# A change to a kernel

A Trainium2 kernel in raw Bass for eight cores. Each change is traced through the code before it is run; then its result is given, and at the end why.

## The inputs

From the reference program:

~~~python
kernel_name = 'mk_sandwich_d1_jaxref_2048_f36910'
def setup_inputs(seed: int = 0):
    np.random.seed(seed)
    _w = jnp.asarray
    def _L0_attn_setup():
        import jax, jax.numpy as jnp
        import numpy as np
        BATCH, SEQ, EMBED, STATE = (4, 2048, 2048, 16)
        key = jax.random.key(seed)
        ks = jax.random.split(key, 8)
        s = 0.02
        return {'x': jax.random.normal(ks[0], (BATCH, SEQ, EMBED), jnp.float32), 'proj_in_w': jax.random.normal(ks[1], (EMBED, EMBED), jnp.float32) * s, 'proj_in_b': jnp.zeros((EMBED,), jnp.float32), 'proj_out_w': jax.random.normal(ks[2], (EMBED, EMBED), jnp.float32) * s, 'proj_out_b': jnp.zeros((EMBED,), jnp.float32), 'A': jax.random.normal(ks[3], (EMBED, STATE), jnp.float32) * 0.01, 'B_w': jax.random.normal(ks[4], (STATE, EMBED), jnp.float32) * s, 'C_w': jax.random.normal(ks[5], (EMBED, STATE), jnp.float32) * s, 'D_param': jnp.ones((EMBED,), jnp.float32)}
    _L0_attn_in = _L0_attn_setup()
    def _L0_ffn_setup():
        import jax, jax.numpy as jnp
        import numpy as np
        HIDDEN = 2048
        INTER = 8192
        B, S = (4, 1024)
        def _qmatmul(x, w_int8, scale):
            y = jnp.einsum('bsh,ho->bso', x, w_int8.astype(x.dtype))
            return y * scale
        key = jax.random.key(seed)
        ks = jax.random.split(key, 7)
        x = jax.random.normal(ks[0], (B, S, HIDDEN), dtype=jnp.float32)
        w_gate = jax.random.randint(ks[1], (HIDDEN, INTER), -128, 128, dtype=jnp.int32).astype(jnp.int8)
        w_up = jax.random.randint(ks[2], (HIDDEN, INTER), -128, 128, dtype=jnp.int32).astype(jnp.int8)
        w_down = jax.random.randint(ks[3], (INTER, HIDDEN), -128, 128, dtype=jnp.int32).astype(jnp.int8)
        s_gate = jax.random.uniform(ks[4], (INTER,), dtype=jnp.float32) * 0.02 + 0.001
        s_up = jax.random.uniform(ks[5], (INTER,), dtype=jnp.float32) * 0.02 + 0.001
        s_down = jax.random.uniform(ks[6], (HIDDEN,), dtype=jnp.float32) * 0.02 + 0.001
        return {'x': x, 'w_gate': w_gate, 'w_up': w_up, 'w_down': w_down, 's_gate': s_gate, 's_up': s_up, 's_down': s_down}
    _L0_ffn_in = _L0_ffn_setup()
    _d = {
        "L0_attn_x": _L0_attn_in["x"],
        "L0_attn_proj_in_w": _L0_attn_in["proj_in_w"],
        "L0_attn_proj_in_b": _L0_attn_in["proj_in_b"],
        "L0_attn_proj_out_w": _L0_attn_in["proj_out_w"],
        "L0_attn_proj_out_b": _L0_attn_in["proj_out_b"],
        "L0_attn_A": _L0_attn_in["A"],
        "L0_attn_B_w": _L0_attn_in["B_w"],
        "L0_attn_C_w": _L0_attn_in["C_w"],
        "L0_attn_D_param": _L0_attn_in["D_param"],
        "L0_ffn_w_gate": _L0_ffn_in["w_gate"],
        "L0_ffn_w_up": _L0_ffn_in["w_up"],
        "L0_ffn_w_down": _L0_ffn_in["w_down"],
        "L0_ffn_s_gate": _L0_ffn_in["s_gate"],
        "L0_ffn_s_up": _L0_ffn_in["s_up"],
        "L0_ffn_s_down": _L0_ffn_in["s_down"],
    }
    _x0 = _d["L0_attn_x"]
    _d["L0_attn_x"] = jax.random.normal(jax.random.fold_in(jax.random.key(seed), 1), (4, 2048, 2048), dtype=_x0.dtype)
    del _x0
    return _d
~~~

## The kernel

This version passes the check below. Parts that the changes do not touch are left out, as marked.

~~~python
import contextlib
import numpy as np
import ml_dtypes
import concourse.bass as bass
import concourse.mybir as mybir
from concourse.bass_utils import run_bass_kernel_spmd
F32 = mybir.dt.float32
BF16 = mybir.dt.bfloat16
I8 = mybir.dt.int8
U8 = mybir.dt.uint8
AF = mybir.ActivationFunctionType
ALU = mybir.AluOpType
D = 2048
DT = 16
TOUT = 1024
PAD = 64
T = PAD + TOUT
# ... lines 18 to 20 left out
IT = 64
EPS = 1e-5
# ... lines 23 to 32 left out
N_BW, N_CW, N_WO, N_FF = DT, DT + 1, DT + 2, DT + 12
NF = 4
QP = IT // 2
OP = DT // 2
CH = 8
# ... lines 38 to 44 stand in the diff
    early += [(t, w) for t in (4, 5, 6) for w in (0, 1)]
    early += [(t, 2) for t in range(4)]
    late = [(t, w) for t in range(4, DT) for w in ((2,) if t < 7 else (0, 1, 2))]
    return early, late
# ... lines 49 to 61 left out
def seven_units():
    units = []
    for c in range(QP // CH):
        for q in range(CH * c + (1 if c else NF), CH * c + CH + 1):
            if q < QP:
                units += [("g", q, 0), ("u", q, 0)]
        if c < QP // CH - 1:
            units += [("d", c, o) for o in range(OP)]
    return units
SU = seven_units()
NU = len(SU)
# ... lines 73 to 79 stand in the diff
INP_BANK.update({g: (0, 1, 2, 3, 6, 7)[i % 6] for i, g in enumerate(LATE)})
PACK_CAST = {k: k - 2 for k in range(2, 8)} | {k: k - 3 for k in range(9, 15)}
RG = {g: i for i, g in enumerate(read_groups())}
OUT = {g[1:]: i for i, g in enumerate([g for g in read_groups() if g[0] == "out"])}
# ... lines 84 to 88 left out
def build_program():
    nc = bass.Bass("TRN2", target_bir_lowering=False)
    d_xp = nc.dram_tensor("xpad", [128, DT * PAD], F32, kind="ExternalInput").ap()
    d_x = nc.dram_tensor("xT", [128, DT * TOUT], F32, kind="ExternalInput").ap()
# ... lines 93 to 99 left out
    d_wgu = nc.dram_tensor("wgu_q", [QP, 2, 128, 4096], I8, kind="ExternalInput").ap()
    d_wd = nc.dram_tensor("wd_q", [QP // CH, OP, 128, 4096], I8, kind="ExternalInput").ap()
# ... lines 102 to 104 left out
    d_out = nc.dram_tensor("out_xT", [128, DT * TOUT], F32, kind="ExternalOutput").ap()
    d_y = nc.dram_tensor("y_part", [OP, 128, 2048], F32, kind="Internal").ap()
# ... lines 107 to 109 left out
    pb = [es.enter_context(nc.psum_tensor(f"pb{i}", [128, 512], F32))
          for i in range(8)]
    def sem(name):
        return es.enter_context(nc.semaphore(name))
# ... lines 114 to 119 left out
    def REG(name, off, part, cols, dtype):
        return nc.alloc_sbuf_tensor_at(name, [part, cols], dtype,
                                       offset=arena_base + off).ap()
    O_X = 0
    O_XN = 65536
    O_F = O_XN + 34816
    O_PK = O_F + 34816
    O_TMP = O_PK + 24576
    O_RING = O_F + 65536
    O_CON = O_RING + R * 4096
    O_M1 = O_CON + 1792
    O_S = O_M1 + 4096
    XT = REG("XT", O_X, 128, DT * TOUT, F32)
    XN = REG("XN", O_XN, 128, DT * T, BF16)
    XP = REG("XP", O_F, 128, DT * T, BF16)
# ... lines 135 to 137 left out
    COLS = REG("COLS", O_CON, 128, 192, F32)
    AVGB = REG("AVGB", O_CON + 768, 128, 128, BF16)
    AVGF = REG("AVGF", O_CON + 1024, 128, 128, F32)
    EO = REG("EO", O_CON + 1536, 128, 128, BF16)
    M1 = REG("M1", O_M1, 128, TOUT, F32)
    SGC, SUC = COLS[:, 0:64], COLS[:, 64:128]
    SDC, BOUTC = COLS[:, 128:144], COLS[:, 144:160]
    DCOL, BINC = COLS[:, 160:176], COLS[:, 176:192]
# ... lines 146 to 165 left out
    VAR = REG("VAR", O_TMP + 4096, 128, 512, F32)
    FUS = REG("FUS", O_X, 128, 9 * 7 * 512, BF16)
    XF = REG("XF", O_F, 128, 5 * 8 * 512, BF16)
# ... lines 169 to 175 stand in the diff
        ((O_M1, O_M1 + 2048, O_S), (O_S + 2048, O_S + 4096, O_S + 6144)))]
    NSG = REG("NSG", O_CON + 1536, 128, 64, F32)
    NSD = BINC
    YS = REG("YS", O_M1, 128, 512, F32)
    YQ = REG("YQ", O_M1 + 2048, 128, 512, F32)
# ... lines 181 to 186 stand in the diff
        return XT[:, j * TOUT + c0:j * TOUT + c1]
    def XNj(j, c0, c1):
        return XN[:, j * T + c0:j * T + c1]
    def XPj(j, c0, c1):
        return XP[:, j * T + c0:j * T + c1]
# ... lines 192 to 197 left out
    def FU(q, f):
        c0 = ((q % 9) * 7 + f - 1) * 512
        return FUS[:, c0:c0 + 512]
    def XFORM(f, p):
# ... lines 202 to 205 left out
        c0 = ((4, 1, 3, 7, 6).index(f) * 8 + p) * 512
        return XF[:, c0:c0 + 512]
    def FRAW(q, i):
        return FR[:, (2 * q + i) * 512:(2 * q + i + 1) * 512]
    def GAP(g):
        return XNF[:, 1088 * g + 288:1088 * g + 800]
    def GQ(q, k):
        return GAP(4 * (q % 2) + k)
    def YQD(o, k):
        return GAP(4 * ((o + 1) % 2) + k)
    def YE(w, t):
# ... lines 217 to 224 stand in the diff
        return RING[:, (n % R) * 2048:(n % R + 1) * 2048]
    xpad3 = XPAD.rearrange("p (j c) -> p j c", j=DT)
    xn3 = XN.rearrange("p (j c) -> p j c", j=DT)
# ... lines 228 to 237 stand in the diff
    sig3 = SIGA.rearrange("p (j s) -> p j s", j=DT)
    sig83 = SIG8.rearrange("p (j s) -> p j s", j=DT)
    pkf4 = [p.rearrange("p (j o s) -> p j o s", j=8, o=NO) for p in PKF]
    NPAD = PAD - A0
    xpad_in, a_in, const_in, out_st = sem("xpad_in"), sem("a_in"), sem("const_in"), sem("out_st")
    x_in = [[sem(f"x_in{w}_{q}") for q in range(4)] for w in range(3)]
    ring_in = [sem(f"ring_in{i}") for i in range(R)]
    wx_in = [sem(f"wx_in{i}") for i in range(6)]
    sig_exp, sig_vec = sem("sig_exp"), sem("sig_vec")
    l1_cast, l1_sq, l1_stat = sem("l1_cast"), sem("l1_sq"), sem("l1_stat")
    l1_mean, l1_act, l1_var = sem("l1_mean"), sem("l1_act"), sem("l1_var")
    l1_pad, l1_sub, xn_vec = sem("l1_pad"), sem("l1_sub"), sem("xn_vec")
    inp_mm, xp_act = sem("inp_mm"), sem("xp_act")
    pow_done, pack_act = sem("pow_done"), sem("pack_act")
    z_mm, sp_act, dr_vec = sem("z_mm"), sem("sp_act"), sem("dr_vec")
    grp_mm, grp_out = sem("grp_mm"), sem("grp_out")
    tap_done, ss_mm, ss_act = sem("tap_done"), sem("ss_mm"), sem("ss_act")
    sq_act, st_mm = sem("sq_act"), sem("st_mm")
    ch_mean, ch_act, ch_var = sem("ch_mean"), sem("ch_act"), sem("ch_var")
    nrm_sub, nrm_mul, nrm_add = sem("nrm_sub"), sem("nrm_mul"), sem("nrm_add")
    q2_act, q2_mm, x2_sub, x2n_vec = sem("q2_act"), sem("q2_mm"), sem("x2_sub"), sem("x2n_vec")
    x1_st = sem("x1_st")
    neg_vec = sem("neg_vec")
    fl_mm, fl_gate, fl_fuse, fl_copy = sem("fl_mm"), sem("fl_gate"), sem("fl_fuse"), sem("fl_copy")
    xf_vec, fl_form = sem("xf_vec"), sem("fl_form")
    a_mm, b_mm, c_mm, d_mm = sem("a_mm"), sem("b_mm"), sem("c_mm"), sem("d_mm")
    n2_act, n23_act, s1_act, silu_act = sem("n2_act"), sem("n23_act"), sem("s1_act"), sem("silu_act")
    wsum_vec = sem("wsum_vec")
    c21_vec, d_vec, c12_vec = sem("c21_vec"), sem("d_vec"), sem("c12_vec")
    c11_vec, c22_vec = sem("c11_vec"), sem("c22_vec")
# ... lines 268 to 274 stand in the diff
        e.wait_ge(ring_in[n % R], 16 * (n // R + 1))
    def act_table(e, set_name):
        from concourse.hw_specs import get_activation_tables
        sid = list(get_activation_tables(nc.m.arch).keys()).index(set_name)
# ... lines 279 to 286 left out
    def wout_wait(e, t):
        if t < 8:
            ring_wait(e, N_WO + t)
        elif t < 14:
            e.wait_ge(wx_in[t - 8], 16)
        else:
            ring_wait(e, N_WO + t - 6)
    def sync_program(e):
        e.dma_start(out=XPAD, in_=d_xp).then_inc(xpad_in, 16)
        for w, (m0, m1) in enumerate(MAINW):
            if w == 1:
                ring_wait(e, 0)
            if w == 2:
                ring_wait(e, 2)
# ... lines 301 to 303 left out
        for w in range(2):
            for j0 in range(0, DT, 2):
                e.wait_ge(nrm_add, 16 * w + j0 + 2)
                e.dma_start(out=o_dr[:, j0:j0 + 2, 512 * w:512 * w + 512],
                            in_=x_sb[:, j0:j0 + 2, 512 * w:512 * w + 512]).then_inc(x1_st, 16)
        def part_in(c, o):
            s = (o + 1) % 2
            q = CH * c + 7 + o % 2
            e.wait_ge(y_st[s], 16 * (4 * c + o // 2))
            e.wait_ge(fuse_vec, 4 * (q - NF + 1))
            e.dma_start(out=gaps[:, 4 * s:4 * s + 4, 288:800], in_=y_dr[o]).then_inc(y_ld[s], 16)
        def part_out(c, o):
            s = (o + 1) % 2
            if c == 0:
                e.wait_ge(c22_vec, UI[("d", c, o)] + 1)
                e.wait_ge(c11_vec, UI[("d", c, o)] + 1)
                e.wait_ge(c12_vec, UI[("d", c, o)] + 1)
                e.wait_ge(c21_vec, UI[("d", c, o)] + 1)
            else:
                e.wait_ge(yadd_vec, 4 * (OP * (c - 1) + o + 1))
            e.dma_start(out=y_dr[o], in_=gaps[:, 4 * s:4 * s + 4, 288:800]).then_inc(y_st[s], 16)
        for c in range(QP // CH - 1):
            if c > 0:
                part_in(c, 0)
                part_in(c, 1)
            for o in range(OP):
# ... lines 330 to 337 stand in the diff
                e.wait_ge(y_st[1], 16 * 12)
                e.wait_ge(fuse_vec, 4 * (QP - 1 - NF))
# ... lines 340 to 352 stand in the diff
        def ring_load(n):
            dst = RT(n)[0:16, :] if n == N_CW else RT(n)
            e.dma_start(out=dst, in_=ring_src[n]).then_inc(ring_in[n % R], 16)
# ... lines 356 to 373 left out
        for t in list(range(8)) + [14, 15]:
            e.wait_ge(grp_mm, RG[("out", 1, t)] + 1)
            ring_load(N_WO + (t if t < 8 else t - 6) + R)
# ... lines 377 to 397 stand in the diff
            e.dma_start(out=dst, in_=src).then_inc(const_in, 16)
        act_table(e, "natural_log_exp_and_others")
        e.wait_ge(a_in, 16)
        e.activation(out=SIG8, in_=SIGA, func=AF.Exp, scale=-1.0).then_inc(sig_exp, 1)
        def ln1_squares(w):
            a1 = AW[w][1]
            m0, m1 = MAINW[w]
            if w == 0:
                e.wait_ge(xpad_in, 16)
                e.activation(out=xq3[:, :, A0:PAD], in_=xpad3[:, :, A0:PAD],
                             func=AF.Square).then_inc(l1_sq, 1)
            for j in range(DT):
                if j % 4 == 0:
                    e.wait_ge(x_in[w][j // 4], 16)
                e.activation(out=XPj(j, m0 + PAD, a1), in_=Xj(j, m0, m1),
                             func=AF.Square).then_inc(l1_sq, 1)
        def ln1_rstd(w):
# ... lines 415 to 419 left out
            e.activation(out=L1V[:, 0:n], in_=pb[bs][:, 0:n], func=AF.Square).then_inc(l1_act, 1)
            e.copy(out=M1[:, m0:m1], in_=pb[bs][:, m0 + PAD - a0:n]).then_inc(l1_mean, 1)
            e.wait_ge(l1_var, w + 1)
            e.activation(out=L1V[:, 0:n], in_=L1V[:, 0:n], func=AF.Ln).then_inc(l1_act, 1)
            e.wait_ge(l1_act, 3 * w + 2)
            e.activation(out=L1I[:, 0:n], in_=L1V[:, 0:n], func=AF.Exp, scale=-0.5).then_inc(l1_act, 1)
        def xp_evict(t, w):
            a0, a1 = AW[w]
            e.wait_ge(inp_mm, INP[(t, w)] + 1)
            e.activation(out=XPj(t, a0, a1), in_=pb[INP_BANK[(t, w)]][:, 0:a1 - a0],
                         func=AF.Identity, bias=BINC[:, t:t + 1]).then_inc(xp_act, 1)
# ... lines 431 to 449 left out
        for k, (t, w) in enumerate(LATE):
            xp_evict(t, w)
            if k + 1 in PACK_CAST:
                h, g = divmod(PACK_CAST[k + 1], NG)
                e.wait_ge(pow_done, pow_vec(g, h))
                e.copy(out=PK[:, (g * DT + 8 * h) * 128:(g * DT + 8 * h + 8) * 128],
                       in_=PKF[g % 2]).then_inc(pack_act, 1)
        for w, (a0, a1) in enumerate(AW):
# ... lines 458 to 464 left out
            e.activation(out=SPT[:, 0:n], in_=SPT[:, 0:n], func=AF.Exp, scale=-1.0).then_inc(sp_act, 1)
            e.wait_ge(sp_act, 3 * w + 2)
            e.activation(out=SPT[:, 0:n], in_=SPT[:, 0:n], func=AF.Ln, bias=1.0).then_inc(sp_act, 1)
        def state_copy(w):
            e.wait_ge(ss_mm, w + 1)
            e.copy(out=SST[w], in_=pb[6 + w][0:16, 0:512]).then_inc(ss_act, 1)
        def out_square(w, t):
# ... lines 472 to 475 left out
            e.activation(out=SQ[(n + 1) % 2], in_=YW(w, t), func=AF.Square).then_inc(sq_act, 1)
        def rstd(c, bs, mean_ap):
            if bs is not None:
                e.copy(out=MB, in_=pb[bs][:, 0:512]).then_inc(ch_mean, 1)
            e.activation(out=VAR, in_=mean_ap, func=AF.Square).then_inc(ch_act, 1)
            e.wait_ge(ch_var, c + 1)
            e.activation(out=VAR, in_=VAR, func=AF.Ln).then_inc(ch_act, 1)
            e.wait_ge(ch_act, 3 * c + 2)
            e.activation(out=INV, in_=VAR, func=AF.Exp, scale=-0.5).then_inc(ch_act, 1)
        def x1_square(w, j):
            k = 16 * w + j
            e.wait_ge(nrm_add, k + 1)
            if k >= 2:
                e.wait_ge(q2_mm, k - 1)
            e.activation(out=SQ[2 + j % 2], in_=XW(w, j), func=AF.Square).then_inc(q2_act, 1)
# ... lines 491 to 497 left out
        for t in range(2, DT):
            if t < 10:
                x1_square(0, 2 * t - 4)
            if t == 10:
                e.wait_ge(q2_mm, 16)
                e.wait_ge(nrm_add, 16)
# ... lines 504 to 510 left out
        def fill_gate(h, q, i):
# ... lines 512 to 516 left out
            e.activation(out=GF[i], in_=pb[i][:, 0:512], func=AF.Silu,
                         scale=(SGC if h else NSG)[:, col:col + 1]).then_inc(fl_gate, 1)
# ... lines 519 to 539 left out
        e.wait_ge(nrm_add, 32)
# ... lines 541 to 544 left out
        e.wait_ge(x1_st, 256)
        for q in range(NF):
# ... lines 547 to 550 left out
            e.copy(out=FU(q, 2), in_=FRAW(q, 0)).then_inc(fl_copy, 1)
        def free_unit(u):
            kind, x, o = SU[u]
            if kind == "g":
                e.wait_ge(c12_vec, u + 1)
                e.wait_ge(c22_vec, u + 1)
                e.wait_ge(c11_vec, u + 1)
            elif kind == "u":
                e.wait_ge(fuse_vec, 4 * (x - NF + 1))
            elif x == 0:
                e.wait_ge(c12_vec, u + 1)
                e.wait_ge(c22_vec, u + 1)
                e.wait_ge(c11_vec, u + 1)
            else:
                e.wait_ge(yadd_vec, 4 * (OP * (x - 1) + o + 1))
        def silu(u, k):
            q = SU[u][1]
            e.wait_ge((c11_vec, c12_vec, c21_vec, c22_vec)[k], u + 1)
# ... lines 569 to 571 left out
            e.activation(out=GQ(q, k), in_=GQ(q, k), func=AF.Silu,
                         scale=(SGC if k % 2 else NSG)[:, col:col + 1]).then_inc(silu_act, 1)
        for u, (kind, x, o) in enumerate(SU):
# ... lines 575 to 581 left out
            e.copy(out=n2, in_=pb[UB[u % 3]][:, 0:512]).then_inc(n2_act, 1)
            e.wait_ge(b_mm, u + 1)
            e.copy(out=s1, in_=pb[PBK[u % 2]][:, 0:512]).then_inc(s1_act, 1)
# ... lines 585 to 587 left out
            e.wait_ge(c_mm, u + 1)
            e.copy(out=n23, in_=pb[UB[u % 3]][:, 0:512]).then_inc(n23_act, 1)
            if u > 0 and SU[u - 1][0] == "g":
# ... lines 591 to 620 stand in the diff
        e.wait_ge(sig_vec, 1)
        e.reciprocal(out=SIGA, in_=SIG8).then_inc(sig_vec, 1)
        e.wait_ge(sig_vec, 2)
# ... lines 624 to 637 left out
        def ln1_apply(w):
# ... lines 639 to 644 left out
            e.scalar_tensor_tensor(out=L1V[:, 0:n], in0=pb[bq][:, 0:n], scalar=EPS,
                                   in1=L1V[:, 0:n], op0=ALU.add,
# ... lines 647 to 657 left out
            for j0 in range(0, DT, 2):
                for j in (j0, j0 + 1):
# ... lines 660 to 663 left out
                if j0 == 0:
                    e.wait_ge(l1_act, 3 * w + 3)
                for j in (j0, j0 + 1):
# ... lines 667 to 693 left out
        for w, (a0, a1) in enumerate(AW):
            n = a1 - a0
            e.wait_ge(sp_act, 3 * w + 3)
            e.scalar_tensor_tensor(out=DR[:, a0:a1], in0=pb[ZB[w]][:, 0:n], scalar=0.0,
                                   in1=SPT[:, 0:n], op0=ALU.max, op1=ALU.add).then_inc(dr_vec, 1)
# ... lines 699 to 723 left out
        def y_state(w, t):
            i = RG[("y", w, t)]
            c0 = PAD + 512 * w
            e.wait_ge(grp_mm, i + 1)
            e.scalar_tensor_tensor(out=XPj(t, c0, c0 + 512), in0=XPj(t, c0, c0 + 512),
                                   scalar=DCOL[:, t:t + 1], in1=pb[i % 4][:, 0:512],
                                   op0=ALU.mult, op1=ALU.add).then_inc(grp_out, 1)
        def out_evict(w, t):
            i = RG[("out", w, t)]
            e.wait_ge(grp_mm, i + 1)
            e.scalar_tensor_tensor(out=YW(w, t), in0=pb[i % 4][:, 0:512], scalar=BOUTC[:, t:t + 1],
                                   in1=YW(w, t), op0=ALU.add, op1=ALU.add).then_inc(grp_out, 1)
        def variance(c, bq):
            e.wait_ge(ch_act, 3 * c + 1)
            e.scalar_tensor_tensor(out=VAR, in0=pb[bq][:, 0:512], scalar=EPS, in1=VAR,
                                   op0=ALU.add, op1=ALU.subtract).then_inc(ch_var, 1)
        def norm_head(w, j0, c):
            e.wait_ge(ch_act, 3 * c + 3)
            for j in (j0, j0 + 1):
                k = 16 * w + j
                if k >= 2:
                    e.wait_ge(nrm_mul, k - 1)
                if j < 2 and w > 0:
                    e.wait_ge(x2n_vec, 16)
                e.tensor_sub(out=T1[j % 2], in0=YW(w, j), in1=MB).then_inc(nrm_sub, 1)
            for j in (j0, j0 + 1):
                k = 16 * w + j
                e.wait_ge(nrm_sub, k + 1)
                if k >= 2:
                    e.wait_ge(nrm_add, k - 1)
                e.tensor_mul(out=T2[j % 2], in0=T1[j % 2], in1=INV).then_inc(nrm_mul, 1)
        def norm_add(w, j):
            e.wait_ge(nrm_mul, 16 * w + j + 1)
            e.tensor_add(out=XW(w, j), in0=XW(w, j), in1=T2[j % 2]).then_inc(nrm_add, 1)
# ... lines 758 to 833 left out
        for j0 in range(0, 8, 2):
            x2n_pair(1, j0, 3)
        fill_first(3)
        for j0 in range(8, DT, 2):
# ... lines 838 to 869 left out
        def forms(q, r11, r12, r21, r22, done):
# ... lines 871 to 874 left out
            e.tensor_sub(out=FU(q, 7), in0=r21, in1=r22).then_inc(done, 1)
        e.wait_ge(x1_st, 256)
# ... lines 877 to 894 left out
        def gate_free(q):
            if q > CH:
                c = (q - 1) // CH - 1
                e.wait_ge(y_st[q % 2], 16 * (4 * c + (4 if q - 1 > CH * (c + 1) or q % 2 else 0)))
# ... lines 899 to 930 left out
        def c11(u):
# ... lines 932 to 941 left out
            else:
                e.wait_ge(yadd_vec, 4 * (OP * (x - 1) + o) + 1)
                e.wait_ge(c12_vec, u + 1)
            e.wait_ge(d_mm, u + 1)
            e.wait_ge(s1_act, u + 1)
            e.tensor_sub(out=dst, in0=pb[VB[u % 3]][:, 0:512], in1=s1).then_inc(c11_vec, 1)
        def c22(u):
# ... lines 949 to 953 left out
            elif kind == "d" and x == 0:
                dst = YQD(o, 3)
            else:
                e.wait_ge(c11_vec, u + 1)
            e.tensor_add(out=dst, in0=pb[UB[u % 3]][:, 0:512], in1=s1).then_inc(c22_vec, 1)
        def fuse(u, k):
# ... lines 960 to 963 left out
            last = q >= QP - CH
            dst = (FU(q, 2), FU(q, 3) if last else BT[q % 2][:, 0:512],
                   FU(q, 4) if last else BT[q % 2][:, 512:1024], FU(q, 5))[k]
            e.wait_ge((c11_vec, c12_vec, c21_vec, c22_vec)[k], u + 1)
            e.wait_ge(silu_act, n + (3, 2, 1, 4)[k])
            if k in (1, 2) and not last and q - NF >= 2:
                e.wait_ge(form_vec, 5 * (q - NF - 1))
            e.scalar_tensor_tensor(out=dst, in0=src, scalar=SUC[:, col:col + 1], in1=GQ(q, k),
                                   op0=ALU.mult, op1=ALU.mult).then_inc(fuse_vec, 1)
        def y_add(u, k):
# ... lines 974 to 976 left out
            e.wait_ge((c11_vec, c12_vec, c21_vec, c22_vec)[k], u + 1)
# ... lines 978 to 980 left out
        for u in range(NU + 1):
            before = SU[u - 1] if u else ("", 0, 0)
            if u < NU:
                c21(u)
            if u + 1 < NU:
# ... lines 986 to 1003 left out
            if u + 1 < NU:
                weight_sum(u + 1, "7")
                weight_sum(u + 1, "6")
            if u < NU:
                dsum(u)
                c12(u)
            if before[0] == "u" and before[1] < QP - CH:
                q = before[1]
# ... lines 1012 to 1064 stand in the diff
            n = a1 - a0
            bs, bq = LNB[w]
            if w == 0:
                e.wait_ge(const_in, 80)
# ... lines 1069 to 1072 left out
            for j in range(DT):
                e.wait_ge(l1_cast, 16 * w + j + 2)
                e.matmul(pb[bs][:, 0:n], AVGB, XNj(j, a0, a1), start=j == 0, stop=j == DT - 1)
                e.wait_ge(l1_sq, 16 * w + j + 2)
                m = e.matmul(pb[bq][:, 0:n], AVGB, XPj(j, a0, a1), start=j == 0, stop=j == DT - 1)
            m.then_inc(l1_stat, 1)
        def bank_wait(t, w):
# ... lines 1080 to 1083 left out
            elif b > 3:
                e.wait_ge(l1_mean, 2)
                e.wait_ge(l1_var, 2)
        def in_proj_j(ts, w):
            a0, a1 = AW[w]
            for j in range(DT):
# ... lines 1090 to 1092 left out
                for t in ts:
                    if j == 0:
                        ring_wait(e, t)
# ... lines 1096 to 1100 left out
        def in_proj_t(t, ws):
            ring_wait(e, t)
# ... lines 1103 to 1125 left out
        ring_wait(e, N_BW)
# ... lines 1127 to 1145 left out
        def state_sum(w):
            e.wait_ge(tap_done, tap_adds(w + 1, 5))
            e.wait_ge(dr_vec, 4)
            for o in range(NO):
                c0 = 7 + 512 * w - o
# ... lines 1151 to 1170 left out
        def x1_stat(w, j):
            if j == 0:
                e.wait_ge(ch_act, 1 + 6 * w)
                e.wait_ge(ch_mean, w + 1)
# ... lines 1175 to 1205 left out
        ring_wait(e, N_CW)
# ... lines 1207 to 1221 left out
        def fill_wait(h, q, kind, i):
            k = 2 * (NF * h + q) + kind
            n = 2 * (NF * h + q) + i
            ring_wait(e, N_FF + 2 * k)
            ring_wait(e, N_FF + 2 * k + 1)
# ... lines 1227 to 1230 left out
        def fill_mm(h, q, kind, i, j):
            n = N_FF + 2 * (2 * (NF * h + q) + kind)
            p = j // 2
            slot = n if j % 2 == i else n + 1
# ... lines 1235 to 1264 left out
        def rhs(u, f, p):
            kind, x, o = SU[u]
            return FU(CH * x + p, f) if kind == "d" else XFORM(f, p)
        def product(u, bank, g, f, start, stop):
            n = N_FF + 2 * (K_SU + u)
# ... lines 1270 to 1272 left out
            else:
                ring_wait(e, n)
                wt = QA(n, 0 if g == "3" else 1)
# ... lines 1276 to 1279 left out
        def phase_a(u):
            kind, x, o = SU[u]
            if u == 0:
# ... lines 1283 to 1285 left out
                e.wait_ge(ch_act, 10)
                e.wait_ge(ch_var, 4)
            if kind == "d" and o == 0:
                e.wait_ge(fl_form, 5 * NF)
                e.wait_ge(fl_copy, NF)
                e.wait_ge(form_vec, 5 * (CH * x + CH - NF))
            if u >= 3:
                e.wait_ge(c11_vec, u - 2)
                e.wait_ge(c22_vec, u - 2)
# ... lines 1295 to 1305 left out
        def phase_d(u):
# ... lines 1307 to 1309 left out
            product(u, UB[u % 3], "6", 6, False, True).then_inc(d_mm, 1)
        for u in range(NU):
            phase_a(u)
            phase_b(u)
            if u:
# ... lines 1315 to 1364 stand in the diff
            sync_program(e)
        @block.gpsimd
        def _(e):
            gpsimd_program(e)
        @block.scalar
        def _(e):
            scalar_program(e)
        @block.vector
        def _(e):
            vector_program(e)
        @block.tensor
        def _(e):
# ... lines 1377 to 1423 left out
def _prep_core(x, b, h):
    f32 = np.float32
    xt = np.ascontiguousarray(x[b].T.astype(f32))
    main = xt[:, h * TOUT:(h + 1) * TOUT]
    pad = np.zeros((D, PAD), f32) if h == 0 else xt[:, TOUT - PAD:TOUT]
# ... lines 1429 to 1451 left out
~~~

## The check

Each version is built for the chip and then run in the instruction-level simulator with its race detector on. The run must end, and the outputs must be finite and agree with the reference within bounds. A version can fail by a data race, a semaphore race, a deadlock, NaN or inf, wrong values, a read of memory that it has not written, or a refusal by the build. The simulator fills memory that was never written with NaN and refuses most reads of bytes that still belong to an earlier tile.

## Change 1, to the kernel above

~~~diff
--- before.py
+++ after.py
@@ -38,7 +38,7 @@
 GSEQ = {"2": 0, "1": 1, "5": 2, "7": 3, "6": 4}
 VB, UB, PBK = (0, 1, 2), (3, 4, 5), (6, 7)
 DB = (0, 2, 3, 5)
-PAIR_AT = (20, 22, 23, 25, 26, 28, 29, 31)
+PAIR_AT = [(20, 23, 26, 29, 32, 33, 34, 36), (37, 38, 39, 40, 41, 42, 43, 44)]
 def inproj_groups():
     early = [(0, 0), (1, 0), (2, 0), (3, 0)]
     early += [(t, 1) for t in range(4)]
@@ -73,7 +73,8 @@
 UI = {x: i for i, x in enumerate(SU)}
 K_SU = 4 * NF
 K_DP = K_SU + NU
-NK = K_DP + 2 * OP
+NK = K_DP + OP // 2
+LAST = [(0, 512), (512, 256), (768, 256)]
 EARLY, LATE = inproj_groups()
 INP = {g: i for i, g in enumerate(EARLY + LATE)}
 INP_BANK = {g: i % 4 for i, g in enumerate(EARLY)}
@@ -169,7 +170,10 @@
     GSUM = [REG(f"GSUM{i}", O_F + 40960 + 10240 * i, 128, 5 * 1024, BF16) for i in range(2)]
     FR = REG("FR", O_F + 51200, 128, 2 * NF * 512, BF16)
     BT = [REG(f"BT{i}", O_F + 61440 + 2048 * i, 128, 2 * 512, BF16) for i in range(2)]
-    XR = REG("XR", O_F, 128, DT * TOUT, F32)
+    WD2 = REG("WD2", O_F, 128, OP // 2 * 4096, BF16)
+    T2H = REG("T2H", O_F + 32768, 128, DT * 512, F32)
+    T2Q = [REG(f"T2Q{i}", O_F + 32768 + 16384 * i, 128, DT * 256, F32) for i in range(2)]
+    XBQ = REG("XBQ", O_X, 128, 9 * 7 * 256, F32)
     XNF = REG("XNF", O_XN, 128, DT * T // 2, F32)
     GF = [REG("GF0", O_S, 128, 512, F32), REG("GF1", O_M1, 128, 512, F32)]
     SN = [[REG(f"SN{i}_{k}", o, 128, 512, F32) for k, o in enumerate(t)] for i, t in enumerate(
@@ -181,6 +185,9 @@
     MBE = REG("MBE", O_S, 128, 512, BF16)
     INVE = REG("INVE", O_S + 1024, 128, 512, BF16)
     VARE = REG("VARE", O_S + 2048, 128, 512, F32)
+    MB5 = REG("MB5", O_M1 + 1024, 128, 256, BF16)
+    INV5 = REG("INV5", O_M1 + 1536, 128, 256, BF16)
+    VAR5 = REG("VAR5", O_M1 + 3072, 128, 256, F32)
     T1E = [REG(f"T1E{i}", O_S + 4096 + 1024 * i, 128, 512, BF16) for i in range(2)]
     SQE = [REG(f"SQE{i}", O_S + 6144 + 1024 * i, 128, 512, BF16) for i in range(2)]
     def Xj(j, c0, c1):
@@ -217,8 +224,28 @@
         if w == 0:
             return YW(t % 2, t)
         return FU(24 + t // 2, 6 if t % 2 else 1)
-    def XRW(w, j):
-        return XR[:, j * TOUT + 512 * w:j * TOUT + 512 * w + 512]
+    def YEQ(ph, t):
+        if ph == 0:
+            return YE(0, t)
+        return YE(1, t)[:, 256 * ph - 256:256 * ph]
+    def TZ(ph, t):
+        if ph == 0:
+            return T2H[:, 512 * t:512 * t + 512]
+        return T2Q[ph - 1][:, 256 * t:256 * t + 256]
+    def T1Q(t):
+        if t < 14:
+            return FUS[:, 5 * 3584 + 256 * t:5 * 3584 + 256 * t + 256]
+        return T1E[t % 2][:, 0:256]
+    def XB(t):
+        c0 = (((24 + t - 8) % 9) * 7 + 6) * 256
+        return XBQ[:, c0:c0 + 256]
+    def YGAP(i):
+        return GAP(2 * (i // 2 % 4) + i % 2)[:, 0:LAST[i // DT][1]]
+    def WD(o, half, k):
+        if o < OP // 2:
+            return QA(N_FF + 2 * (K_DP + o) + half, k)
+        c0 = (2 * (o - OP // 2) + half) * 2048 + 1024 * k
+        return WD2[:, c0:c0 + 1024]
     def QA(n, k):
         return RT(n)[:, 1024 * k:1024 * k + 1024]
     def RT(n):
@@ -228,10 +255,12 @@
     xq3 = XP.rearrange("p (j c) -> p j c", j=DT)
     x_sb = XT.rearrange("p (j c) -> p j c", j=DT)
     x_dr = d_x.rearrange("p (j c) -> p j c", j=DT)
-    xr_sb = XR.rearrange("p (j c) -> p j c", j=DT)
+    t2h_sb = T2H.rearrange("p (j c) -> p j c", j=DT)
+    t2q_sb = [v.rearrange("p (j c) -> p j c", j=DT) for v in T2Q]
+    xbq = XBQ.rearrange("p (s f c) -> p s f c", s=9, f=7)
     gaps = XNF.rearrange("p (g c) -> p g c", g=8)
     y_dr = [d_y[o].rearrange("p (k c) -> p k c", k=4) for o in range(OP)]
-    y_half = [d_y[o].rearrange("p (i h c) -> p i h c", i=2, h=2) for o in range(OP)]
+    y_half = [d_y[o].rearrange("p (i c) -> p i c", i=2) for o in range(OP)]
     xnw = XN.rearrange("p (i g c) -> p g i c", i=8, g=2)
     xfm = XF.rearrange("p (f i c) -> p f i c", f=5, i=8)
     o_dr = d_out.rearrange("p (j c) -> p j c", j=DT)
@@ -268,7 +297,9 @@
     fuse_vec, form_vec, yadd_vec = sem("fuse_vec"), sem("form_vec"), sem("yadd_vec")
     y_st, y_ld = [sem(f"y_st{i}") for i in range(2)], [sem(f"y_ld{i}") for i in range(2)]
     ye_ld = [sem(f"ye_ld{i}") for i in range(4)]
-    dp_mm, dp_vec = sem("dp_mm"), sem("dp_vec")
+    wd_in = [sem(f"wd_in{i}") for i in range(OP // 2)]
+    dp_mm, dp_vec, xb_in, fin_st = sem("dp_mm"), sem("dp_vec"), sem("xb_in"), sem("fin_st")
+    fs_mm = sem("fs_mm")
     y_act, ysq_act, ys_vec, yq_vec, yst_mm = (
         sem("y_act"), sem("ysq_act"), sem("ys_vec"), sem("yq_vec"), sem("yst_mm"))
     def ring_wait(e, n):
@@ -330,8 +361,9 @@
                 part_out(c, o)
                 if c > 0 and o + 2 < OP:
                     part_in(c, o + 2)
-        for i in range(2 * OP):
-            h, o = divmod(i, OP)
+        for i in range(3 * OP):
+            ph, o = divmod(i, OP)
+            c0, n = LAST[ph]
             g = 2 * (i % 4)
             if i == 0:
                 e.wait_ge(y_st[0], 16 * 12)
@@ -340,13 +372,24 @@
             if i == 2:
                 e.wait_ge(fuse_vec, 4 * (QP - NF))
             if i >= 4:
-                e.wait_ge(y_act, 2 * (i - 4) + 2)
-            e.dma_start(out=gaps[:, g:g + 2, 288:800], in_=y_half[o][:, :, h, :]).then_inc(ye_ld[i % 4], 16)
+                e.wait_ge(dp_vec, 2 * (i - 4) + 2)
+            e.dma_start(out=gaps[:, g:g + 2, 288:288 + n],
+                        in_=y_half[o][:, :, c0:c0 + n]).then_inc(ye_ld[i % 4], 16)
+            if i == 2 * OP:
+                e.wait_ge(d_mm, NU)
+                e.wait_ge(x1_st, 256)
+                e.dma_start(out=xbq[:, 6:9, 6, :], in_=o_dr[:, 8:11, 768:1024]).then_inc(xb_in, 16)
+                e.dma_start(out=xbq[:, 0:5, 6, :], in_=o_dr[:, 11:16, 768:1024]).then_inc(xb_in, 16)
+        for j0 in range(8, DT, 2):
+            e.wait_ge(nrm_add, 32 + j0 - 8 + 2)
+            e.dma_start(out=o_dr[:, j0:j0 + 2, 768:1024],
+                        in_=t2q_sb[1][:, j0:j0 + 2, :]).then_inc(fin_st, 16)
+        e.wait_ge(fin_st, 64)
     ring_src = [d_win[t] for t in range(DT)] + [d_bw, d_cw]
     ring_src += [d_wout[t] for t in list(range(8)) + [14, 15]]
     unit_src = [d_wgu[q, k] for _ in range(2) for q in range(NF) for k in range(2)]
     unit_src += [d_wd[x, o] if kind == "d" else d_wgu[x, kind == "u"] for kind, x, o in SU]
-    unit_src += [d_wd[QP // CH - 1, o] for _ in range(2) for o in range(OP)]
+    unit_src += [d_wd[QP // CH - 1, o] for o in range(OP // 2)]
     for src in unit_src:
         ring_src += [src[:, 0:2048], src[:, 2048:4096]]
     def gpsimd_program(e):
@@ -377,21 +420,30 @@
         for k in range(NK - R // 2):
             if k < K_SU:
                 e.wait_ge(fl_mm, 2 * k + 2)
-            elif k < K_DP:
+            else:
                 e.wait_ge(c_mm, k - K_SU + 1)
                 e.wait_ge(wsum_vec, 5 * (k - K_SU + 1))
-            else:
-                e.wait_ge(dp_mm, 2 * (k - K_DP) + 2)
             ring_load(N_FF + 2 * k + R)
             ring_load(N_FF + 2 * k + R + 1)
+        e.wait_ge(d_mm, NU)
+        for i in range(OP // 2):
+            for half in range(2):
+                c0 = (2 * i + half) * 2048
+                e.dma_start(out=WD2[:, c0:c0 + 2048],
+                            in_=d_wd[QP // CH - 1, OP // 2 + i][:, 2048 * half:2048 * half + 2048]
+                            ).then_inc(wd_in[i], 16)
         e.wait_ge(x1_st, 256)
-        for w in range(2):
-            for j0 in range(0, DT, 2):
-                e.wait_ge(nrm_mul, 16 * (2 + w) + j0 + 2)
-                e.dma_start(out=o_dr[:, j0:j0 + 2, 512 * w:512 * w + 512],
-                            in_=xr_sb[:, j0:j0 + 2, 512 * w:512 * w + 512],
+        for j0 in range(0, DT, 2):
+            e.wait_ge(nrm_mul, 32 + j0 + 2)
+            e.dma_start(out=o_dr[:, j0:j0 + 2, 0:512], in_=t2h_sb[:, j0:j0 + 2, :],
+                        accum_op=ALU.add).then_inc(out_st, 16)
+        for ph in (1, 2):
+            c0 = LAST[ph][0]
+            for j0 in range(0, DT if ph == 1 else 8, 4):
+                e.wait_ge(nrm_mul, 32 + 16 * ph + j0 + 4)
+                e.dma_start(out=o_dr[:, j0:j0 + 4, c0:c0 + 256], in_=t2q_sb[ph - 1][:, j0:j0 + 4, :],
                             accum_op=ALU.add).then_inc(out_st, 16)
-        e.wait_ge(out_st, 256)
+        e.wait_ge(out_st, 224)
     def scalar_program(e):
         e.dma_start(out=SIGA, in_=d_a).then_inc(a_in, 16)
         for dst, src in [(AVGB, d_avgb), (COLS, d_cols), (AVGF, d_avgf), (MASK, d_mask), (EO, d_eo)]:
@@ -591,30 +643,46 @@
                 silu(u - 1, 0)
                 silu(u - 1, 3)
         act_table(e, "natural_log_exp_and_others")
-        def down(i):
-            w, t = divmod(i, DT)
+        def y_scale(i):
+            ph, t = divmod(i, DT)
+            e.wait_ge(ye_ld[i // 2 % 4], 16 * (i // 8 + 1))
+            e.activation(out=YGAP(i), in_=YGAP(i), func=AF.Identity,
+                         scale=(SDC if ph else NSD)[:, t:t + 1]).then_inc(y_act, 1)
+        def y_square(i):
+            ph, t = divmod(i, DT)
             e.wait_ge(dp_vec, i + 1)
-            e.activation(out=YE(w, t), in_=GAP(2 * (i // 2 % 4) + i % 2), func=AF.Identity,
-                         scale=(SDC if w else NSD)[:, t:t + 1]).then_inc(y_act, 1)
-            e.wait_ge(y_act, i + 1)
-            if i >= 2:
+            if ph == 2 and t >= 2:
+                e.wait_ge(fs_mm, t - 1)
+            elif i >= 2:
                 e.wait_ge(yq_vec, i - 1)
-            e.activation(out=SQE[i % 2], in_=YE(w, t), func=AF.Square).then_inc(ysq_act, 1)
-        def last_rstd(c):
-            e.wait_ge(yst_mm, c - 3)
-            if c == 5:
+            e.activation(out=SQE[i % 2][:, 0:LAST[ph][1]], in_=YEQ(ph, t),
+                         func=AF.Square).then_inc(ysq_act, 1)
+        def last_rstd(ph):
+            c, n = 4 + ph, LAST[ph][1]
+            mb, inv, var = ((MBE, INVE, VARE), (MB5, INV5, VAR5), (MBE, INVE, VARE))[ph]
+            p = pb[(6, 6, 1)[ph]][:, 0:n]
+            if ph == 2:
+                e.wait_ge(fs_mm, DT)
                 e.wait_ge(nrm_mul, 48)
-            e.copy(out=MBE, in_=pb[6][:, 0:512]).then_inc(ch_mean, 1)
-            e.activation(out=VARE, in_=pb[6][:, 0:512], func=AF.Square).then_inc(ch_act, 1)
+            else:
+                e.wait_ge(yst_mm, ph + 1)
+            e.copy(out=mb[:, 0:n], in_=p).then_inc(ch_mean, 1)
+            e.activation(out=var[:, 0:n], in_=p, func=AF.Square).then_inc(ch_act, 1)
             e.wait_ge(ch_var, c + 1)
-            e.activation(out=VARE, in_=VARE, func=AF.Ln).then_inc(ch_act, 1)
+            e.activation(out=var[:, 0:n], in_=var[:, 0:n], func=AF.Ln).then_inc(ch_act, 1)
             e.wait_ge(ch_act, 3 * c + 2)
-            e.activation(out=INVE, in_=VARE, func=AF.Exp, scale=-0.5).then_inc(ch_act, 1)
-        for i in range(2 * DT):
-            down(i)
+            e.activation(out=inv[:, 0:n], in_=var[:, 0:n], func=AF.Exp, scale=-0.5).then_inc(ch_act, 1)
+        for i in range(3):
+            y_scale(i)
+        for i in range(3 * DT):
+            if i + 3 < 3 * DT:
+                y_scale(i + 3)
+            y_square(i)
             if i == DT + 2:
-                last_rstd(4)
-        last_rstd(5)
+                last_rstd(0)
+            if i == 2 * DT + 2:
+                last_rstd(1)
+        last_rstd(2)
     def vector_program(e):
         e.wait_ge(sig_exp, 1)
         e.tensor_scalar_add(out=SIG8, in0=SIG8, scalar1=1.0).then_inc(sig_vec, 1)
@@ -1012,53 +1080,85 @@
                 e.wait_ge(fuse_vec, 4 * (q - NF + 1))
                 forms(q, FU(q, 2), BT[q % 2][:, 0:512], BT[q % 2][:, 512:1024], FU(q, 5), form_vec)
         def down_add(i):
-            g = GAP(2 * (i // 2 % 4) + i % 2)
+            ph, t = divmod(i, DT)
+            n = LAST[ph][1]
             e.wait_ge(dp_mm, i + 1)
-            e.wait_ge(ye_ld[i // 2 % 4], 16 * (i // 8 + 1))
-            e.tensor_add(out=g, in0=pb[DB[i % 4]][:, 0:512], in1=g).then_inc(dp_vec, 1)
+            e.wait_ge(y_act, i + 1)
+            e.scalar_tensor_tensor(out=YEQ(ph, t), in0=pb[DB[i % 4]][:, 0:n],
+                                   scalar=(SDC if ph else NSD)[:, t:t + 1], in1=YGAP(i),
+                                   op0=ALU.mult, op1=ALU.add).then_inc(dp_vec, 1)
         def y_sums(i):
-            w, t = divmod(i, DT)
-            e.wait_ge(y_act, i + 1)
+            ph, t = divmod(i, DT)
+            n = LAST[ph][1]
+            e.wait_ge(dp_vec, i + 1)
             if t == 0:
-                if w == 1:
+                if ph == 1:
                     e.wait_ge(yst_mm, 1)
-                e.tensor_copy(out=YS, in_=YE(w, t)).then_inc(ys_vec, 1)
+                e.tensor_copy(out=YS[:, 0:n], in_=YEQ(ph, t)).then_inc(ys_vec, 1)
                 e.wait_ge(ysq_act, i + 1)
-                e.tensor_copy(out=YQ, in_=SQE[i % 2]).then_inc(yq_vec, 1)
+                e.tensor_copy(out=YQ[:, 0:n], in_=SQE[i % 2][:, 0:n]).then_inc(yq_vec, 1)
             else:
                 e.wait_ge(ys_vec, i)
-                e.tensor_add(out=YS, in0=YS, in1=YE(w, t)).then_inc(ys_vec, 1)
+                e.tensor_add(out=YS[:, 0:n], in0=YS[:, 0:n], in1=YEQ(ph, t)).then_inc(ys_vec, 1)
                 e.wait_ge(ysq_act, i + 1)
                 e.wait_ge(yq_vec, i)
-                e.tensor_add(out=YQ, in0=YQ, in1=SQE[i % 2]).then_inc(yq_vec, 1)
-        def last_var(c):
-            e.wait_ge(ch_act, 3 * c + 1)
-            e.scalar_tensor_tensor(out=VARE, in0=pb[7][:, 0:512], scalar=EPS, in1=VARE,
+                e.tensor_add(out=YQ[:, 0:n], in0=YQ[:, 0:n], in1=SQE[i % 2][:, 0:n]).then_inc(yq_vec, 1)
+        def last_var(ph):
+            n = LAST[ph][1]
+            var = (VARE, VAR5, VARE)[ph][:, 0:n]
+            e.wait_ge(ch_act, 3 * (4 + ph) + 1)
+            e.scalar_tensor_tensor(out=var, in0=pb[(7, 7, 4)[ph]][:, 0:n], scalar=EPS, in1=var,
                                    op0=ALU.add, op1=ALU.subtract).then_inc(ch_var, 1)
-        def last_pair(w, j0):
-            b, c = 2 + w, 4 + w
+        def last_pair(ph, j0):
+            b, c, n = 2 + ph, 4 + ph, LAST[ph][1]
+            mb, inv = ((MBE, INVE), (MB5, INV5))[ph]
             e.wait_ge(ch_act, 3 * c + 3)
-            e.wait_ge(ch_mean, 3 + w)
-            e.wait_ge(d_mm, NU)
+            e.wait_ge(ch_mean, 3 + ph)
+            if ph == 0:
+                e.wait_ge(d_mm, NU)
+            else:
+                e.wait_ge(out_st, 64)
             for j in (j0, j0 + 1):
-                if j >= 2 or w:
+                if j >= 2 or ph:
                     e.wait_ge(nrm_mul, 16 * b + j - 1)
-                e.tensor_sub(out=T1E[j % 2], in0=YE(w, j), in1=MBE).then_inc(nrm_sub, 1)
+                e.tensor_sub(out=T1E[j % 2][:, 0:n], in0=YEQ(ph, j), in1=mb[:, 0:n]).then_inc(nrm_sub, 1)
             for j in (j0, j0 + 1):
                 e.wait_ge(nrm_sub, 16 * b + j + 1)
-                e.tensor_mul(out=XRW(w, j), in0=T1E[j % 2], in1=INVE).then_inc(nrm_mul, 1)
-        for i in range(2 * DT + 1):
-            if i < 2 * DT:
-                down_add(i)
-            if i > 0:
+                e.tensor_mul(out=TZ(ph, j), in0=T1E[j % 2][:, 0:n], in1=inv[:, 0:n]).then_inc(nrm_mul, 1)
+        def last_sub(j):
+            e.tensor_sub(out=T1Q(j), in0=YEQ(2, j), in1=MBE[:, 0:256]).then_inc(nrm_sub, 1)
+        def last_mul(j):
+            e.wait_ge(nrm_sub, 64 + j + 1)
+            e.tensor_mul(out=TZ(2, j), in0=T1Q(j), in1=INVE[:, 0:256]).then_inc(nrm_mul, 1)
+        for i in range(3 * DT):
+            down_add(i)
+            if 0 < i <= 2 * DT:
                 y_sums(i - 1)
             if i == DT + 3:
-                last_var(4)
-            if i in PAIR_AT:
-                last_pair(0, 2 * PAIR_AT.index(i))
-        last_var(5)
-        for j0 in range(0, DT, 2):
-            last_pair(1, j0)
+                last_var(0)
+            if i == 2 * DT + 3:
+                last_var(1)
+            for ph in range(2):
+                if i in PAIR_AT[ph]:
+                    last_pair(ph, 2 * PAIR_AT[ph].index(i))
+        e.wait_ge(nrm_mul, 64)
+        last_var(2)
+        e.wait_ge(ch_mean, 5)
+        for j in range(8):
+            last_sub(j)
+        e.wait_ge(ch_act, 21)
+        e.wait_ge(out_st, 128)
+        for j in range(8):
+            last_mul(j)
+        for j in range(8, DT):
+            last_sub(j)
+        e.wait_ge(xb_in, 32)
+        for j0 in range(8, DT, 2):
+            last_mul(j0)
+            last_mul(j0 + 1)
+            for j in (j0, j0 + 1):
+                e.wait_ge(nrm_mul, 64 + j + 1)
+                e.tensor_add(out=TZ(2, j), in0=TZ(2, j), in1=XB(j)).then_inc(nrm_add, 1)
     def tensor_program(e):
         def ln1_stats(w):
             a0, a1 = AW[w]
@@ -1315,50 +1415,70 @@
                 phase_d(u - 1)
             phase_c(u)
         phase_d(NU - 1)
-        def down_mm(i, q, last):
-            w, t = divmod(i, DT)
-            n = N_FF + 2 * (K_DP + i // 2)
-            p, r = q - (QP - CH), t % 2
+        def down_mm(i, q):
+            ph, t = divmod(i, DT)
+            n = LAST[ph][1]
+            o, r = divmod(t, 2)
+            p = q - (QP - CH)
             if q == QP - CH:
-                ring_wait(e, n)
-                ring_wait(e, n + 1)
+                if o < OP // 2:
+                    ring_wait(e, N_FF + 2 * (K_DP + o))
+                    ring_wait(e, N_FF + 2 * (K_DP + o) + 1)
+                else:
+                    e.wait_ge(wd_in[o - OP // 2], 32)
                 if i >= 4:
                     e.wait_ge(dp_vec, i - 3)
             if q == QP - 1 and i < 4:
                 e.wait_ge(fuse_vec, 4 * (QP - NF))
-            b = pb[DB[i % 4]][:, 0:512]
             for k in range(2):
-                slot = n if k == r else n + 1
-                m = e.matmul(b, QA(slot, r)[:, p * 128:(p + 1) * 128],
-                             FU(q, ((2, 4), (3, 5))[w][k]),
+                f = (2, 4)[k] if ph == 0 else (3, 5)[k]
+                c0 = 256 if ph == 2 else 0
+                m = e.matmul(pb[DB[i % 4]][:, 0:n], WD(o, 0 if k == r else 1, r)[:, p * 128:(p + 1) * 128],
+                             FU(q, f)[:, c0:c0 + n],
                              start=q == QP - CH and k == 0, stop=q == QP - 1 and k == 1)
             if q == QP - 1:
                 m.then_inc(dp_mm, 1)
-        def final_stats(w):
-            if w:
+        def final_stats(ph):
+            n = LAST[ph][1]
+            if ph:
                 e.wait_ge(ch_act, 13)
                 e.wait_ge(ch_mean, 3)
                 e.wait_ge(ch_var, 5)
             else:
                 e.wait_ge(s1_act, NU)
-            e.wait_ge(ys_vec, 16 * w + 16)
-            e.matmul(pb[6][:, 0:512], AVGF, YS, start=True, stop=True)
-            e.wait_ge(yq_vec, 16 * w + 16)
-            e.matmul(pb[7][:, 0:512], AVGF, YQ, start=True, stop=True).then_inc(yst_mm, 1)
+            e.wait_ge(ys_vec, 16 * ph + 16)
+            e.matmul(pb[6][:, 0:n], AVGF, YS[:, 0:n], start=True, stop=True)
+            e.wait_ge(yq_vec, 16 * ph + 16)
+            e.matmul(pb[7][:, 0:n], AVGF, YQ[:, 0:n], start=True, stop=True).then_inc(yst_mm, 1)
+        def tile_stat(t):
+            if t == 0:
+                e.wait_ge(c11_vec, NU)
+                e.wait_ge(c22_vec, NU)
+            i = 2 * DT + t
+            e.wait_ge(dp_vec, i + 1)
+            e.matmul(pb[1][:, 0:256], AVGB, YEQ(2, t), start=t == 0, stop=t == DT - 1)
+            e.wait_ge(ysq_act, i + 1)
+            e.matmul(pb[4][:, 0:256], AVGB, SQE[i % 2][:, 0:256], start=t == 0,
+                     stop=t == DT - 1).then_inc(fs_mm, 1)
         e.wait_ge(c11_vec, NU - 1)
         e.wait_ge(c22_vec, NU - 1)
         e.wait_ge(fuse_vec, 4 * (QP - 1 - NF))
         for i in range(4):
             for q in range(QP - CH, QP - 1):
-                down_mm(i, q, False)
+                down_mm(i, q)
         for i in range(4):
-            down_mm(i, QP - 1, True)
-        for i in range(4, 2 * DT):
+            down_mm(i, QP - 1)
+        for i in range(4, 3 * DT):
             for q in range(QP - CH, QP):
-                down_mm(i, q, False)
+                down_mm(i, q)
             if i == DT + 1:
                 final_stats(0)
-        final_stats(1)
+            if i == 2 * DT + 1:
+                final_stats(1)
+            if i >= 2 * DT + 2:
+                tile_stat(i - 2 * DT - 2)
+        tile_stat(DT - 2)
+        tile_stat(DT - 1)
     with nc.Block() as block:
         @block.sync
         def _(e):
~~~

### Trace

1. The hunks in order.
- Constants: `PAIR_AT` becomes two lists, `NK = K_DP + OP // 2`, and `LAST` splits 1024 columns into 512 + 256 + 256.
- Buffers: `XR` goes. `WD2`, `T2H`, `T2Q`, `XBQ`, `MB5`, `INV5` and `VAR5` come, with `YEQ`, `TZ`, `T1Q`, `XB`, `YGAP` and `WD`.
- Views: `t2h_sb`, `t2q_sb`, `xbq` and `y_half` as (i c).
- Semaphores: `wd_in[4]`, `xb_in`, `fin_st`, `fs_mm`.
- Sync: 24 partial loads, two residual loads, four plain final stores.
- GpSimd: shorter ring loop, `WD2` loads, 8 + 4 + 2 accumulating stores on `out_st`.
- Scalar: `y_scale`, `y_square` and a three-phase `last_rstd`.
- Vector: fused `down_add`, new waits on `out_st`, and a phase 2 tail.
- Tensor: three phases, and `tile_stat` in banks 1 and 4.

2. Regions. `WD2` is 4·4096·2 = 32768 bytes at `O_F`. `T2H` is 16·512·4 = 32768 at `O_F + 32768` and ends exactly at `O_RING`. `T2Q[0]` covers T2H tiles 0..7, and `T2Q[1]` covers tiles 8..15. `XBQ` is 64512 bytes, the size of `FUS`. XB(8..15) lands in slots 6,7,8,0,1,2,3,4, field 7. The loads `6:9` from tiles 8:11 and `0:5` from 11:16 match. Field 7 of those slots is not read by the last down products (fields 2 to 5) or by YE (fields 1 and 6). `T1Q` fills slot 5 exactly, since 14·256 = 3584. All of this closes behind `e.wait_ge(d_mm, NU)` or a later `dp_mm`.

3. Ring. NF = 4 gives K_SU = 16. The units are 10+8, 16+8, 16+8 and 14, so NU = 80, K_DP = 96 and NK = 100. R is left out. With R = 8 the loop runs k = 0..95 and its last wait is `c_mm` 80, which is reachable. The last load is N_FF+199, the last entry of `ring_src`. Slots 192..199 remain resident for all three phases, and tiles o = 4..7 use `WD2` after `wd_in` 32, the total of both halves. A smaller R would ask for more than 80, but the line that sets it is not shown. The room after `O_RING` is consistent with eight.

4. Partials. Transfer i serves tiles 2i and 2i+1. Tile 0 waits `ye_ld[0]` 16, tile 18 waits `ye_ld[1]` 48, and tile 47 waits `ye_ld[3]` 96. Transfer 9 fills ye_ld[1] for the third time, so 48 is right. Transfer 23 is the sixth fill of ye_ld[3], which gives 96. Reuse of a gap waits `dp_vec` 2(i-4)+2, after both `down_add` reads. Each `ye_ld` has one load in flight. Columns 0:512, 512:768 and 768:1024 match scales NSD, SDC, SDC and fields (2,4), (3,5), (3,5).

5. Does the scalar lookahead lock up? At i = 18, `y_scale(21)` needs transfer 10, which waits `dp_vec` 14. `y_square(18)` waits `dp_vec` 19, so 14 has long passed. `last_rstd(0)` follows `y_square(18)` and needs `yst_mm` 1, issued after down_mm(17). `last_var(0)` at Vector trip 19 then meets `ch_act` 13. For phase 1, final_stats(1) sits at PE trip 33, before `tile_stat(0)`, so `y_square(34)` with `fs_mm` 1 can proceed. No cycle appears.

6. PSUM. Unit 79 uses banks 1 and 4, since 79 % 3 = 1, and DB is 0, 2, 3, 5. `tile_stat` waits `c11_vec` NU and `c22_vec` NU before writing banks 1 and 4. Banks 6 and 7 are reused for phase 1 behind `ch_act` 13, `ch_mean` 3 and `ch_var` 5. Each reuse of a DB bank waits `dp_vec` i-3. No bank is shared without order.

7. Small buffers. `MB5` and `INV5` lie in YS's upper kilobyte and `VAR5` in YQ's. Phase 0's full-width reads end at `yst_mm` 1, and phase 1 uses only the lower halves. `MBE`, `INVE` and `VARE` are rewritten after `nrm_mul` 48, when phase 0 has finished reading them. SQE in phase 2 is released by `fs_mm` t-1, after the PE read two tiles back. Final counts agree: `ch_mean` 5, `ch_act` 21, `nrm_sub` 64+j+1, `nrm_add` 32+2 to 32+8.

8. Operands. `down_add` takes one PSUM input, one SBUF input and a pointer scalar, and writes bf16 to SBUF, which is legal. The cast and accumulating transfers are on GpSimd, where the Trainium skill's DMA page requires them. The plain stores are on sync.

9. Now `out_st`. GpSimd issues eight phase 0 stores, each after `e.wait_ge(nrm_mul, 32 + j0 + 2)` with `.then_inc(out_st, 16)`. Nothing on GpSimd waits for one before issuing the next. Vector finishes phase 0 at trip 36, where `nrm_mul` reaches 48, so all eight can be in flight, worth 128. At trip 37 `last_pair(1, 0)` runs `e.wait_ge(out_st, 64)` and then writes `TZ(1, 0)`, the first bytes of T2H tile 0.

10. Does 64 imply that the stores of tiles 0..7 have finished reading? The DMA page of the Trainium skill states that engines finish independently, and that with several DMAs in flight on one semaphore an intermediate count can pass before the earlier one has landed. It also states that one queue gives no completion order. Stores j0 = 8..14 can therefore supply part of the 64 while an earlier store is still reading tile 0. No other wait on Vector covers those stores before the phase 1 multiplies.

11. The second wait has the same form: `e.wait_ge(out_st, 128)` before `last_mul(0)` writes `T2Q[1]`. The phase 1 stores, four of 16, may already be adding, since they need only `nrm_mul` 52 and up. Twelve transfers worth 192 can feed a threshold of 128. GpSimd's closing wait for 224 is the full total and is sound.

12. Is partial counting used elsewhere in the printed code? `x_in` is split per quarter, `wx_in` and `wd_in` per tile, `ye_ld` per slot. `x1_st` 256, `const_in` 80, `xb_in` 32 and `fin_st` 64 are full totals. Printed `y_st` waits follow the matching store or a full round. Only `out_st` mixes in-flight transfers under a partial threshold.

13. Ranking. Arithmetic, shapes, banks and progress close. What remains is the first partial wait, `out_st` 64, which different stores' increments can meet, followed by `out_st` 128. The forecast is a semaphore race. The overwrite of `T2H` is its consequence. A pass remains possible if the simulator treats transfers of one GpSimd queue as completing in order.

Verdict before the run: it fails with a semaphore race (chance of passing: 36 in 100).

### Result

The version failed with a semaphore race.

~~~text
SemaphoreRace: DVE (I-6806) waits for semaphore $103 out_st >= 64, which can be met by Pool (I-803) (incremented it to 16), Pool (I-805) (incremented it to 32), Pool (I-807) (incremented it to 48), Pool (I-809) (incremented it to 64) and also by Pool (I-809) (incremented it to 64), Pool (I-811) (incremented it to 80), Pool (I-813) (incremented it to 96), Pool (I-815) (incremented it to 112): on hardware the wait may pass after either.
~~~

## Trying a fix

Steps 9 to 11 of the trace found this: `DVE` waits for `out_st >= 64`, while the phase 0 stores from `Pool (I-811)` and `Pool (I-815)` can supply counts in place of earlier ones. The wait for 128 has the same slip. Each overwritten half needs its own semaphore, awaited at its full total.

~~~diff
--- before.py
+++ after.py
@@ -301,4 +301,5 @@
     dp_mm, dp_vec, xb_in, fin_st = sem("dp_mm"), sem("dp_vec"), sem("xb_in"), sem("fin_st")
     fs_mm = sem("fs_mm")
+    out_hi, out_q = sem("out_hi"), sem("out_q")
     y_act, ysq_act, ys_vec, yq_vec, yst_mm = (
         sem("y_act"), sem("ysq_act"), sem("ys_vec"), sem("yq_vec"), sem("yst_mm"))
@@ -437,5 +438,5 @@
             e.wait_ge(nrm_mul, 32 + j0 + 2)
             e.dma_start(out=o_dr[:, j0:j0 + 2, 0:512], in_=t2h_sb[:, j0:j0 + 2, :],
-                        accum_op=ALU.add).then_inc(out_st, 16)
+                        accum_op=ALU.add).then_inc(out_st if j0 < 8 else out_hi, 16)
         for ph in (1, 2):
             c0 = LAST[ph][0]
@@ -443,6 +444,8 @@
                 e.wait_ge(nrm_mul, 32 + 16 * ph + j0 + 4)
                 e.dma_start(out=o_dr[:, j0:j0 + 4, c0:c0 + 256], in_=t2q_sb[ph - 1][:, j0:j0 + 4, :],
-                            accum_op=ALU.add).then_inc(out_st, 16)
-        e.wait_ge(out_st, 224)
+                            accum_op=ALU.add).then_inc(out_q, 16)
+        e.wait_ge(out_st, 64)
+        e.wait_ge(out_hi, 64)
+        e.wait_ge(out_q, 96)
     def scalar_program(e):
         e.dma_start(out=SIGA, in_=d_a).then_inc(a_in, 16)
@@ -1148,5 +1151,5 @@
             last_sub(j)
         e.wait_ge(ch_act, 21)
-        e.wait_ge(out_st, 128)
+        e.wait_ge(out_hi, 64)
         for j in range(8):
             last_mul(j)
~~~

The four stores of T2H tiles 0..7 alone raise `out_st` to 64, and those of tiles 8..15 alone raise `out_hi` to 64, so each Vector wait is a full total over exactly the bytes rewritten. `out_q` ends at 96, from four and two stores. Two more semaphores should fit: `out_st` is number 103 and about 110 follow it. A second race or a wrong value hidden behind this message is the main risk. Chance of passing: 81 in 100.

The patched version passed the check.

The pass confirms that full waits on separate semaphores clear the race. The patched version was not run on a chip. It cures the fault, adding no order beyond each rewritten half's own stores, and keeps the whole change and its overlap. Moving the stores of tiles 8..15 to `out_hi` answers the reported race; the wait for 128 was not run apart from it, so that it raced too rests on the code alone. "about 110 follow it" rests on `R`, whose line is left out.

## Why change 1 failed

The deciding rule is in the message, and the DMA page of the Trainium skill agrees: transfers in flight on one semaphore can fill an intermediate count before an earlier one has landed. Within one ring a later store's write does come after an earlier store's read, but nothing orders the engines over which a store is spread, so the later stores' counts from some engines can stand in for an earlier store's counts from others. A chip could be harmed: a tile may be overwritten while its accumulating store still reads it. Before the change the only wait on `out_st` in the printed lines was GpSimd's closing one, for the full 256.

The trace in hindsight. Steps 9 and 10 decided it, with the right wait and mechanism.

Step 2 is false in "All of this closes behind `e.wait_ge(d_mm, NU)` or a later `dp_mm`". The T2Q overlay on T2H is guarded only by the `out_st` waits, as steps 9 to 11 then show.

Step 5 gives the wrong reason in "`y_square(18)` waits `dp_vec` 19, so 14 has long passed". `y_scale(21)` is issued before `y_square(18)`; `y_square(17)`, with `dp_vec` 18, is what covers the 14.

Step 3 guessed R = 8, whose line is left out. Step 11's second wait was named by no message; the patched version mends it together with the first. The result settles step 13's doubt: the checker does not take one Pool queue as completing in order.

To carry over. When a buffer is reused behind a DMA semaphore, add up every transfer that can be in flight on it: a threshold below that total does not say which stores finished, unless the transfers that it leaves out are ordered after the wait or after the increments that it counts. Where they are not, a semaphore for each reused half, awaited at its full count, is one cure.
